# A change to a kernel

A Trainium2 kernel in raw Bass. Each change is traced through the code before it is run; then its result is given, and at the end why.

## The inputs

From the reference program:

~~~python
kernel_name = 'mk_prb_d1_jaxref_r4_e9b5a7'
_drawn_inputs = setup_inputs
def setup_inputs(seed: int=0):
    np.random.seed(seed)
    _w = jnp.asarray
    def _L0_attn_setup():
        import jax, jax.numpy as jnp
        import numpy as np
        D_MODEL = 256
        N_HEAD = 16
        SEQ = 512
        BATCH = 2
        key = jax.random.key(seed)
        x = jax.random.normal(key, (BATCH, SEQ, D_MODEL), dtype=jnp.float32)
        return {'x': x}
    _L0_attn_in = _L0_attn_setup()
    def _L0_ffn_setup():
        import jax, jax.numpy as jnp
        import numpy as np
        LORA_DIM = 16
        LORA_TOKEN_INDEX = 1
        B, S, D, H = (4, 512, 256, 1024)
        key = jax.random.key(seed)
        ks = jax.random.split(key, 6)
        x = jax.random.normal(ks[0], (B, S, D), dtype=jnp.float32)
        W1 = jax.random.normal(ks[1], (H, D), dtype=jnp.float32) * 0.02
        b1 = jnp.zeros((H,), dtype=jnp.float32)
        W2 = jax.random.normal(ks[2], (D, H), dtype=jnp.float32) * 0.02
        b2 = jnp.zeros((D,), dtype=jnp.float32)
        scale = jnp.asarray(0.001, dtype=jnp.float32)
        return {'x': x, 'W1': W1, 'b1': b1, 'W2': W2, 'b2': b2, 'scale': scale}
    _L0_ffn_in = _L0_ffn_setup()
    _d = {'L0_attn_x': _L0_attn_in['x'], 'L0_ffn_W1': _L0_ffn_in['W1'], 'L0_ffn_b1': _L0_ffn_in['b1'], 'L0_ffn_W2': _L0_ffn_in['W2'], 'L0_ffn_b2': _L0_ffn_in['b2'], 'L0_ffn_scale': _L0_ffn_in['scale']}
    _x0 = _d['L0_attn_x']
    _d['L0_attn_x'] = jax.random.normal(jax.random.fold_in(jax.random.key(seed), 1), (8, 1024, 256), dtype=_x0.dtype)
    del _x0
    return _d
def setup_inputs(seed=0):
    import zlib
    import numpy as np
    out = dict(_drawn_inputs(seed))
    spreads = {'L0_ffn_b1': (0.0, 0.313), 'L0_ffn_b2': (0.0, 0.1)}
    factors = {}
    for name, (base, spread) in spreads.items():
        noise = np.random.default_rng([zlib.crc32(name.encode()), seed]).standard_normal(out[name].shape)
        drawn = base * np.exp(spread * noise) if base else spread * noise
        out[name] = jnp.asarray(drawn.astype(out[name].dtype))
    for name, factor in factors.items():
        out[name] = (out[name] * factor).astype(out[name].dtype)
    return out
~~~

## The kernel

This version passes the check below.

~~~python
from contextlib import ExitStack
import concourse.bass as bass
from concourse import mybir
FP32 = mybir.dt.float32
FP32R = mybir.dt.float32r
FP16 = mybir.dt.float16
I32 = mybir.dt.int32
ALU = mybir.AluOpType
ACT = mybir.ActivationFunctionType
B, S, D, HID = 8, 1024, 256, 1024
P = 128
HEADS, HD = 16, 16
NT = S // P
DT = D // P
MT = HID // P
BANK = 512
GH = 4
GROUPS = HEADS // GH
VW = 32
QSCALE = 1024.0
EXP_SCALE = HD ** -0.5 / QSCALE ** 2
EPS = 1e-5
CHUNK = 512
NLORA = 4
SLOTS = [
    [(0, 0, 512)],
    [(1, 128, 384), (3, 384, 128)],
    [(0, 512, 512)],
    [(2, 256, 256), (6, 768, 256)],
    [(1, 512, 512)],
    [(4, 512, 512)],
    [(2, 512, 512)],
    [(5, 640, 384), (7, 896, 128)],
    [(3, 512, 512)],
]
NS = len(SLOTS)
HALF0_DONE = 4
SLOTS_SEQ = NS * GROUPS
LEAD = 2
RING = 3
assert all(sum(n for _, _, n in segs) == BANK for segs in SLOTS)
assert sum(n for segs in SLOTS for _, _, n in segs) == sum(S - P * kb for kb in range(NT))
def columns(slot):
    at = 0
    for kb, q0, n in SLOTS[slot]:
        yield kb, q0, n, at, q0 == kb * P
        at += n
DIAG = [any(c[4] for c in columns(i)) for i in range(NS)]
DIAG_BEFORE = [sum(DIAG[:i]) for i in range(NS + 1)]
DIAG_GROUP = DIAG_BEFORE[NS]
def masks_until(slot):
    return slot // NS * DIAG_GROUP + DIAG_BEFORE[slot % NS]
TILES_0, TILES = 2 * LEAD, 2 * SLOTS_SEQ
MASKS_0, MASKS = masks_until(LEAD), DIAG_GROUP * GROUPS
FFN_CHUNKS = S // CHUNK
XT_USES = 4
TB = CHUNK // P
USES_0 = XT_USES
USES = FFN_CHUNKS * (MT + TB) + 2 * GROUPS + XT_USES
GELUS = FFN_CHUNKS * MT
STACK_DMAS = 1 + GH
STORE_DMAS = 3
HEAD_ROWS = 4 * HD
CONST_DMAS = 3
CHAIN = 53
CHAIN_0 = 20
def attention_ffn(nc, x, w1t, w2t, b1, b2, scale, out):
    ctx = ExitStack()
    with ctx:
        def sb(name, shape, dt=FP32):
            return ctx.enter_context(nc.sbuf_tensor(name, shape, dt))
        def pb(name, shape):
            return ctx.enter_context(nc.psum_tensor(name, shape, FP32))
        def sem(name):
            return ctx.enter_context(nc.semaphore(name))
        k_dram = nc.dram_tensor("k_dram", [B, HEADS, HD, 2, S], FP16, kind="Internal").ap()
        q_dram = nc.dram_tensor("q_dram", [B, HEADS, HD, 2, 2, S], FP16, kind="Internal").ap()
        even_dram = nc.dram_tensor("even_dram", [B, 2 * NLORA, D], FP32, kind="Internal").ap()
        q_stack = sb("q_stack", [P, 2, 2, S], FP16)
        k_stack = sb("k_stack", [P, 2, GH, S], FP16)
        probs = sb("probs", [P, RING, GH, BANK])
        v_ones = sb("v_ones", [P, NT, HEADS, VW])
        xn = sb("xn", [P, NT, D])
        xt_w2 = sb("xt_w2", [P, DT * S])
        xt = xt_w2[:, :].rearrange("p (t s) -> p t s", t=DT)
        w2 = xt_w2[:, :].rearrange("p (t o) -> p t o", t=MT)
        w1 = sb("w1", [P, DT, HID])
        xt_hi = sb("xt_hi", [P, DT, S], FP32R)
        xt_lo = sb("xt_lo", [P, DT, S], FP32R)
        xt_pair = sb("xt_pair", [P, 2, DT, S], FP16)
        w1_hi = sb("w1_hi", [P, DT, HID], FP32R)
        w1_lo = sb("w1_lo", [P, DT, HID], FP32R)
        w2_hi = sb("w2_hi", [P, MT, D], FP32R)
        w2_lo = sb("w2_lo", [P, MT, D], FP32R)
        gelu = sb("gelu", [P, 2, CHUNK])
        g_hi = sb("g_hi", [P, MT, CHUNK], FP32R)
        g_lo = sb("g_lo", [P, MT, CHUNK], FP32R)
        even = sb("even", [P, 2 * NLORA, D])
        odd = sb("odd", [P, DT, 2 * NLORA])
        acc = sb("acc", [P, NT, D])
        o_sb = sb("o_sb", [P, 2, BANK])
        rden = sb("rden", [P, TB, GH, 1])
        o_norm = sb("o_norm", [P, TB, GH * HD])
        stats = sb("stats", [P, NT, 6])
        mean_var = sb("mean_var", [P, NT, 2])
        var_eps = sb("var_eps", [P, NT, 1])
        rstd = sb("rstd", [P, NT, 1])
        newton = sb("newton", [P, NT, 1])
        ident = sb("ident", [P, P])
        b1_sb = sb("b1_sb", [P, MT])
        b2_sb = sb("b2_sb", [P, D])
        scale_sb = sb("scale_sb", [P, 1])
        scores = pb("scores", [P, 2, 2 * BANK])
        o_ps = pb("o_ps", [P, 2, BANK])
        work = pb("work", [P, 2, BANK])
        consts_in = sem("consts_in")
        b1_in = sem("b1_in")
        ident_zero, ident_made = sem("ident_zero"), sem("ident_made")
        stack_zeroed, v_ones_made = sem("stack_zeroed"), sem("v_ones_made")
        x_in = [sem("x_in0"), sem("x_in1")]
        acc_in, w1_in, w2_in = sem("acc_in"), sem("w1_in"), sem("w2_in")
        stacks_in = [sem("stacks_in0"), sem("stacks_in1")]
        even_out, even_in, out_stored = sem("even_out"), sem("even_in"), sem("out_stored")
        pair_out = [sem(f"pair_out{t}") for t in range(DT)]
        scores_ready, exp_done, masked, pv_done = sem("scores_ready"), sem("exp_done"), sem("masked"), sem("pv_done")
        o_evac = [sem("o_evac0"), sem("o_evac1")]
        work_ready = sem("work_ready")
        work_free = [sem("work_free0"), sem("work_free1")]
        g_split = sem("g_split")
        w1_ready, w2_ready = sem("w1_ready"), sem("w2_ready")
        xn_ready, pair_ready, xt_split, v_ready = sem("xn_ready"), sem("pair_ready"), sem("xt_split"), sem("v_ready")
        acc_done = sem("acc_done")
        chain = sem("chain")
        block = ctx.enter_context(nc.Block())
        def over_sequences(eng, sequence):
            with eng.Fori(0, B - 1) as b:
                sequence(b, False)
            sequence(B - 1, True)
        def worked_out(eng, value):
            return value if isinstance(value, int) else eng.to_reg(value)
        @block.sync
        def _(sp):
            def load_x(b):
                for half in range(2):
                    blocks = slice(NT // 2 * half, NT // 2 * (half + 1))
                    sp.dma_start(xn[:, blocks, :], x[b, :, :].rearrange("(t p) d -> p t d", p=P)[:, blocks, :])\
                      .then_inc(x_in[half], 16)
            def load_acc(b, half):
                blocks = slice(TB * half, TB * (half + 1))
                sp.dma_start(acc[:, blocks, :], x[b, :, :].rearrange("(t p) d -> p t d", p=P)[:, blocks, :])\
                  .then_inc(acc_in, 16)
            def store_acc(b, half):
                blocks = slice(TB * half, TB * (half + 1))
                sp.wait_ge(acc_done, 2 * b + half + 1)
                sp.dma_start(out[b, :, :].rearrange("(t p) d -> p t d", p=P)[:, blocks, :], acc[:, blocks, :])\
                  .then_inc(out_stored, 16)
            def load_w1():
                sp.dma_start(w1[:, :, :], w1t.rearrange("(t p) h -> p t h", p=P)).then_inc(w1_in, 16)
            def load_w2():
                sp.dma_start(w2, w2t.rearrange("(t p) o -> p t o", p=P)).then_inc(w2_in, 16)
            def exchange_even(b):
                sp.dma_start(even_dram[b, :, :], xn[1:1 + 4 * NLORA:2, 0, :]).then_inc(even_out, 16)
                sp.wait_ge(even_out, 16 * b + 16)
                sp.dma_start(even[:, :, :], even_dram[b, :, :].partition_broadcast(P)).then_inc(even_in, 16)
            def store_pair(b, t):
                heads = slice(HEADS // DT * t, HEADS // DT * (t + 1))
                sp.dma_start(k_dram[b, heads, :, :, :].rearrange("h c a s -> (h c) a s"),
                             xt_pair[:, :, t, :]).then_inc(pair_out[t], 16)
                for half in range(2):
                    sp.dma_start(q_dram[b, heads, :, :, half, :].rearrange("h c a s -> (h c) a s"),
                                 xt_pair[:, half, t, :].unsqueeze(1).broadcast_to([P, 2, S])).then_inc(pair_out[t], 16)
            def load_stacks(b, g):
                sp.dma_start(q_stack[:, g % 2, :, :],
                             q_dram[b, GH * g:GH * (g + 1), :, :, :, :].rearrange("(u h) c a e s -> (h c a e) u s", h=2))\
                  .then_inc(stacks_in[g % 2], 16)
                for j in range(GH):
                    sp.dma_start(k_stack[HEAD_ROWS * (j % 2):HEAD_ROWS * (j % 2 + 1), g % 2, j, :],
                                 k_dram[b, GH * g + j, :, :, :].rearrange("c a s -> (c a) s").unsqueeze(1)
                                 .broadcast_to([2 * HD, 2, S])).then_inc(stacks_in[g % 2], 16)
            load_x(0)
            sp.dma_start(scale_sb[:, :], scale.partition_broadcast(P)).then_inc(consts_in, 16)
            sp.dma_start(b2_sb[:, :], b2.partition_broadcast(P)).then_inc(consts_in, 16)
            sp.dma_start(b1_sb[:, :], b1).then_inc(b1_in, 16)
            load_w1()
            sp.wait_ge(xn_ready, 1)
            exchange_even(0)
            sp.wait_ge(pair_ready, 1)
            store_pair(0, 0)
            sp.wait_ge(pair_out[0], 16 * STORE_DMAS)
            sp.wait_ge(stack_zeroed, 1)
            load_stacks(0, 0)
            load_stacks(0, 1)
            for t in range(1, DT):
                sp.wait_ge(pair_ready, t + 1)
                store_pair(0, t)
            sp.wait_ge(xt_split, 1)
            load_w2()
            for half in range(2):
                load_acc(0, half)
            for t in range(1, DT):
                sp.wait_ge(pair_out[t], 16 * STORE_DMAS)
            def sequence(b, last):
                if not last:
                    sp.wait_ge(v_ready, GROUPS * b + GROUPS)
                    load_x(b + 1)
                sp.wait_ge(scores_ready, TILES * b + 2 * NS)
                load_stacks(b, 2)
                if not last:
                    used, normed = worked_out(sp, b + 1), worked_out(sp, b + 2)
                    sp.wait_ge(w2_ready, used)
                    sp.wait_ge(xn_ready, normed)
                    exchange_even(b + 1)
                    load_w1()
                sp.wait_ge(scores_ready, TILES * b + 4 * NS)
                load_stacks(b, 3)
                if not last:
                    stored, scored = worked_out(sp, 16 * STORE_DMAS * b + 32 * STORE_DMAS), worked_out(sp, TILES * b + 6 * NS)
                    for t in range(DT):
                        sp.wait_ge(pair_ready, DT * b + DT + t + 1)
                        store_pair(b + 1, t)
                    for t in range(DT):
                        sp.wait_ge(pair_out[t], stored)
                    sp.wait_ge(scores_ready, scored)
                    load_stacks(b + 1, 0)
                    sp.wait_ge(xt_split, b + 2)
                    load_w2()
                    sp.wait_ge(scores_ready, TILES * b + TILES + 1)
                    load_stacks(b + 1, 1)
                for half in range(2):
                    store_acc(b, half)
                    if not last:
                        sp.wait_ge(out_stored, 32 * b + 16 * half + 16)
                        load_acc(b + 1, half)
            over_sequences(sp, sequence)
            sp.wait_ge(out_stored, 32 * B)
        @block.gpsimd
        def _(pool):
            pool.memset(k_stack[:, :, :, :].rearrange("p a h s -> p (a h s)").bitcast(FP32), 0.0).then_inc(stack_zeroed, 1)
            pool.memset(ident[:, :], 0.0).then_inc(ident_zero, 1)
            pool.memset(v_ones[:, :, :, HD:HD + 1], 1.0)
            pool.memset(v_ones[:, :, :, HD + 1:VW], 0.0).then_inc(v_ones_made, 1)
            pool.wait_ge(ident_zero, 1)
            pool.affine_select(out=ident[:, :], in_=ident[:, :], compare_op=ALU.not_equal, fill=1.0, base=0,
                               pattern=[[-1, P]], channel_multiplier=1).then_inc(ident_made, 1)
            def mask(b, slot):
                i = slot % NS
                if not DIAG[i]:
                    return
                exps = worked_out(pool, TILES * b + 2 * slot + 2)
                pool.wait_ge(ident_made, 1)
                pool.wait_ge(exp_done, exps)
                for _, _, _, at, diagonal in columns(i):
                    if diagonal:
                        blk = probs[:, slot % RING, :, at:at + P]
                        last = pool.affine_select(out=blk, in_=blk, compare_op=ALU.is_ge, fill=0.0, base=0,
                                                  pattern=[[0, GH], [1, P]], channel_multiplier=-1)
                last.then_inc(masked, 1)
            for slot in range(LEAD):
                mask(0, slot)
            def sequence(b, last):
                for slot in range(LEAD, SLOTS_SEQ if last else SLOTS_SEQ + LEAD):
                    mask(b, slot)
            over_sequences(pool, sequence)
        @block.scalar
        def _(act):
            def exps(b, slot):
                for half in range(2):
                    act.wait_ge(scores_ready, TILES * b + 2 * slot + half + 1)
                    act.activation(probs[:, slot % RING, 2 * half:2 * half + 2, :].rearrange("p h q -> p (h q)"),
                                   scores[:, half, :], ACT.Exp, scale=EXP_SCALE).then_inc(exp_done, 1)
            def gelus(b, c):
                for m in range(MT):
                    use = use_of(b, "ffn1", c, m)
                    act.wait_ge(work_ready, USES_0 + USES * b + use + 1)
                    if m >= 2:
                        act.wait_ge(g_split, GELUS * b + MT * c + m - 1)
                    act.activation(gelu[:, m % 2, :], work[:, use % 2, :], ACT.Gelu,
                                   bias=b1_sb[:, m:m + 1]).then_inc(work_free[use % 2], 1)
            for slot in range(LEAD):
                exps(0, slot)
            act.wait_ge(b1_in, 16)
            def sequence(b, last):
                for slot in range(SLOTS_SEQ):
                    if not last or slot + LEAD < SLOTS_SEQ:
                        exps(b, slot + LEAD)
                    if slot in FFN1_AFTER:
                        gelus(b, FFN1_AFTER.index(slot))
            over_sequences(act, sequence)
        @block.tensor
        def _(pe):
            def bank_for(b, use):
                pe.wait_ge(work_free[use % 2], (USES_0 + USES * b) // 2 + use // 2 if isinstance(b, int)
                           else b * (USES // 2) + USES_0 // 2 + use // 2)
                return use % 2
            def score_tile(b, slot, half):
                g, i = slot // NS % GROUPS, slot % NS
                if i == 0 and half == 0:
                    loads = 16 * STACK_DMAS * (slot // NS // 2 + 1)
                    pe.wait_ge(stacks_in[g % 2], 2 * 16 * STACK_DMAS * b + loads)
                for j in (2 * half, 2 * half + 1):
                    for kb, q0, n, at, _ in columns(i):
                        last = pe.matmul(scores[:, half, (j % 2) * BANK + at:(j % 2) * BANK + at + n],
                                         k_stack[:, g % 2, j, kb * P:(kb + 1) * P],
                                         q_stack[:, g % 2, j // 2, q0:q0 + n], start=at == 0, stop=True,
                                         skip_group_check=True)
                last.then_inc(scores_ready, 1)
            def times_v(b, slot):
                g, i = slot // NS, slot % NS
                if i == 0:
                    pe.wait_ge(v_ready, GROUPS * b + g + 1)
                pe.wait_ge(exp_done, TILES * b + 2 * slot + 2)
                if DIAG[i]:
                    pe.wait_ge(masked, MASKS * b + masks_until(slot + 1))
                for kb, q0, n, at, _ in columns(i):
                    half = q0 // BANK
                    if kb == 0 and g:
                        pe.wait_ge(o_evac[half], GROUPS * b + g)
                    for j in range(GH):
                        last = pe.matmul(o_ps[VW * j:VW * (j + 1), half, q0 % BANK:q0 % BANK + n],
                                         v_ones[:, kb, GH * g + j, :], probs[:, slot % RING, j, at:at + n],
                                         start=kb == 0, stop=True, skip_group_check=True)
                last.then_inc(pv_done, 1)
            def ffn1(b, c):
                tok = slice(CHUNK * c, CHUNK * (c + 1))
                if c == 0:
                    pe.wait_ge(w1_ready, b + 1)
                    pe.wait_ge(xt_split, b + 1)
                for m in range(MT):
                    hid = slice(P * m, P * (m + 1))
                    bank = bank_for(b, use_of(b, "ffn1", c, m))
                    passes = [(w, xx, t) for t in range(DT) for w, xx in ((w1_hi, xt_hi), (w1_hi, xt_lo), (w1_lo, xt_hi))]
                    for n, (w, xx, t) in enumerate(passes):
                        last = pe.matmul(work[:, bank, :], w[:, t, hid], xx[:, t, tok],
                                         start=n == 0, stop=n == len(passes) - 1)
                    last.then_inc(work_ready, 1)
            def ffn2(b, c, tb):
                if tb == 0:
                    pe.wait_ge(w2_ready, b + 1)
                    pe.wait_ge(g_split, GELUS * b + MT * (c + 1))
                tok = slice(P * tb, P * (tb + 1))
                bank = bank_for(b, use_of(b, "ffn2", c, tb))
                passes = [(gg, w, m) for m in range(MT) for gg, w in ((g_hi, w2_hi), (g_hi, w2_lo), (g_lo, w2_hi))]
                for n, (gg, w, m) in enumerate(passes):
                    last = pe.matmul(work[:, bank, 0:D], gg[:, m, tok], w[:, m, :],
                                     start=n == 0, stop=n == len(passes) - 1)
                last.then_inc(work_ready, 1)
            def transpose_o(b, g, half):
                pe.wait_ge(o_evac[half], GROUPS * b + g + 1)
                bank = bank_for(b, use_of(b, "o", g, half))
                for t in range(TB):
                    last = pe.transpose(work[:, bank, P * t:P * (t + 1)], o_sb[:, half, P * t:P * (t + 1)], ident[:, :])
                last.then_inc(work_ready, 1)
            def transpose_xn(b, u):
                if isinstance(b, int) and b < 0:
                    bank = u % 2
                    if u >= 2:
                        pe.wait_ge(work_free[bank], u // 2)
                    pe.wait_ge(xn_ready, 1)
                else:
                    bank = bank_for(b, use_of(b, "xn", u))
                    pe.wait_ge(xn_ready, b + 2)
                for t in range(BANK // P):
                    last = pe.transpose(work[:, bank, P * t:P * (t + 1)],
                                        xn[:, 4 * (u % 2) + t, P * (u // 2):P * (u // 2 + 1)], ident[:, :])
                last.then_inc(work_ready, 1)
            pe.wait_ge(ident_made, 1)
            for u in range(XT_USES):
                transpose_xn(-1, u)
            for slot in range(LEAD):
                for half in range(2):
                    if slot:
                        pe.wait_ge(exp_done, 2 * slot + half - 1)
                    score_tile(0, slot, half)
            def sequence(b, last):
                for slot in range(SLOTS_SEQ):
                    ahead = slot + LEAD if not last or slot + LEAD < SLOTS_SEQ else None
                    for half in range(2):
                        if ahead is not None:
                            pe.wait_ge(exp_done, TILES * b + 2 * ahead + half - 1)
                            score_tile(b, ahead, half)
                        if half == (slot in FFN1_AFTER):
                            times_v(b, slot)
                    for what, *arg in EXTRAS[slot]:
                        if what == "ffn1":
                            ffn1(b, *arg)
                        elif what == "ffn2":
                            ffn2(b, *arg)
                        elif what == "o":
                            transpose_o(b, *arg)
                        elif not last:
                            transpose_xn(b, *arg)
            over_sequences(pe, sequence)
        @block.vector
        def _(dve):
            steps = [0]
            def link(base, ins):
                steps[0] += 1
                ins.then_inc(chain, 1)
                dve.wait_ge(chain, base + steps[0])
            def ln_stats(base, b):
                for t in range(NT):
                    if t % (NT // 2) == 0:
                        dve.wait_ge(x_in[t // (NT // 2)], 16 * b + 16)
                    ins = dve.bn_stats(stats[:, t, :], xn[:, t, :])
                steps[0] += 1
                ins.then_inc(chain, 1)
                count = worked_out(dve, base + steps[0])
                dve.wait_ge(v_ones_made, 1)
                dve.wait_ge(chain, count)
                for t in range(NT):
                    ins = dve.bn_aggr(mean_var[:, t, :], stats[:, t, :])
                link(base, ins)
            def ln_rstd(base):
                link(base, dve.tensor_scalar(var_eps[:, :, :], mean_var[:, :, 1:2], EPS, None, ALU.add))
                link(base, dve.tensor_scalar(newton[:, :, :].bitcast(I32), var_eps[:, :, :].bitcast(I32), 1, None,
                                             ALU.logical_shift_right))
                link(base, dve.tensor_scalar(rstd[:, :, :].bitcast(I32), newton[:, :, :].bitcast(I32), -1.0,
                                             float(0x5F3759DF), ALU.mult, ALU.add))
                for _ in range(3):
                    link(base, dve.scalar_tensor_tensor(newton[:, :, :], rstd[:, :, :], -0.5, rstd[:, :, :], ALU.mult, ALU.mult))
                    link(base, dve.tensor_tensor(newton[:, :, :], newton[:, :, :], var_eps[:, :, :], ALU.mult))
                    link(base, dve.scalar_tensor_tensor(rstd[:, :, :], newton[:, :, :], 1.5, rstd[:, :, :], ALU.add, ALU.mult))
            def ln_apply():
                for t in range(NT):
                    ins = dve.tensor_scalar(xn[:, t, :], xn[:, t, :], mean_var[:, t, 0:1], rstd[:, t, :],
                                            ALU.subtract, ALU.mult)
                ins.then_inc(xn_ready, 1)
            def evac_xt(ready, u, bank):
                dve.wait_ge(work_ready, ready)
                dve.tensor_copy(xt[:, u // 2, BANK * (u % 2):BANK * (u % 2 + 1)], work[:, bank, :])\
                   .then_inc(work_free[bank], 1)
            def split_pair(base, b, t, free):
                dve.wait_ge(work_free[1], free)
                dve.wait_ge(work_free[0], free)
                if not (isinstance(b, int) and b == 0):
                    dve.wait_ge(pair_out[t], 16 * STORE_DMAS * b)
                link(base, dve.tensor_scalar(xt_pair[:, 0, t, :], xt[:, t, :], QSCALE, None, ALU.mult))
                dve.scalar_tensor_tensor(xt_pair[:, 1, t, :], xt[:, t, :], QSCALE, xt_pair[:, 0, t, :],
                                         ALU.mult, ALU.subtract).then_inc(pair_ready, 1)
            def split(base, hi, lo, full, done):
                link(base, dve.tensor_copy(hi, full))
                dve.tensor_tensor(lo, full, hi.bitcast(FP32), ALU.subtract).then_inc(done, 1)
            def scale_odd(base):
                rows = xt[:, :, 2:2 + 4 * NLORA:2]
                link(base, dve.tensor_scalar(odd[:, :, :], rows, scale_sb[:, 0:1], None, ALU.mult))
            def split_xt(base):
                split(base, xt_hi[:, :, :], xt_lo[:, :, :], xt, xt_split)
            def copy_v(g):
                dve.tensor_copy(v_ones[:, :, GH * g:GH * (g + 1), 0:HD],
                                xn[:, :, GH * HD * g:GH * HD * (g + 1)].rearrange("p t (h d) -> p t h d", h=GH))\
                   .then_inc(v_ready, 1)
            def add_m1(base, b):
                dve.wait_ge(w1_in, 16 * b + 16)
                dve.wait_ge(even_in, 16 * b + 16)
                for t in range(DT):
                    for i in range(NLORA):
                        part = w1[:, t, D * i:D * (i + 1)]
                        ins = dve.scalar_tensor_tensor(part, even[:, i, :], odd[:, t, i:i + 1], part, ALU.mult, ALU.add)
                link(base, ins)
                split(base, w1_hi[:, :, :], w1_lo[:, :, :], w1[:, :, :], w1_ready)
            def add_m2(base, b):
                dve.wait_ge(w2_in, 16 * b + 16)
                step = HID // D
                cols = D // NLORA
                w2_v = w2.rearrange("p (c t) o -> p c t o", t=DT)
                for t in range(DT):
                    for i in range(NLORA):
                        part = w2_v[:, :, t, cols * i:cols * (i + 1)]
                        ins = dve.scalar_tensor_tensor(
                            part, even[:, NLORA + i, :].rearrange("p (a c) -> p c a", c=step),
                            odd[:, t, NLORA + i:NLORA + i + 1], part, ALU.mult, ALU.add)
                link(base, ins)
                split(base, w2_hi[:, :, :], w2_lo[:, :, :], w2, w2_ready)
            def evac_o(b, g, half):
                slots = NS * g + (HALF0_DONE if half == 0 else NS)
                dve.wait_ge(pv_done, SLOTS_SEQ * b + slots)
                dve.tensor_copy(o_sb[:, half, :], o_ps[:, half, :]).then_inc(o_evac[half], 1)
            def add_o(base, b, g, half):
                use = use_of(b, "o", g, half)
                dve.wait_ge(work_ready, USES_0 + USES * b + use + 1)
                o_t = work[:, use % 2, :].rearrange("p (t h c) -> p t h c", t=TB, h=GH)
                link(base, dve.reciprocal(rden[:, :, :, :], o_t[:, :, :, HD:HD + 1]))
                norm = o_norm[:, :, :].rearrange("p t (h c) -> p t h c", h=GH)
                ins = dve.tensor_tensor(norm, o_t[:, :, :, 0:HD], rden[:, :, :, :].broadcast_to([P, TB, GH, HD]), ALU.mult)
                ins.then_inc(work_free[use % 2], 1)
                dve.wait_ge(work_free[use % 2], freed(b, use))
                part = acc[:, TB * half:TB * (half + 1), GH * HD * g:GH * HD * (g + 1)]
                return dve.tensor_tensor(part, part, o_norm[:, :, :], ALU.add)
            def freed(b, use):
                return b * (USES // 2) + (USES_0 // 2 + use // 2 + 1)
            def split_gelu(base, b, c):
                for m in range(MT):
                    use = use_of(b, "ffn1", c, m)
                    dve.wait_ge(work_free[use % 2], freed(b, use))
                    split(base, g_hi[:, m, :], g_lo[:, m, :], gelu[:, m % 2, :], g_split)
            def add_ffn(b, c, tb):
                use = use_of(b, "ffn2", c, tb)
                dve.wait_ge(work_ready, USES_0 + USES * b + use + 1)
                part = acc[:, TB * c + tb, :]
                dve.tensor_tensor(part, part, work[:, use % 2, 0:D], ALU.add).then_inc(work_free[use % 2], 1)
                dve.wait_ge(work_free[use % 2], freed(b, use))
            ln_stats(0, 0)
            ln_rstd(0)
            ln_apply()
            for u in range(XT_USES):
                evac_xt(u + 1, u, u % 2)
                if u % 2:
                    split_pair(0, 0, u // 2, u // 2 + 1)
            dve.wait_ge(xn_ready, 1)
            for g in range(GROUPS):
                copy_v(g)
            dve.wait_ge(consts_in, 32)
            scale_odd(0)
            split_xt(0)
            add_m1(0, 0)
            assert steps[0] == CHAIN_0, steps[0]
            def sequence(b, last):
                steps[0] = 0
                base = CHAIN_0 + CHAIN * b
                dve.wait_ge(xt_split, b + 1)
                add_m2(base, b)
                for slot in range(SLOTS_SEQ):
                    g, i = slot // NS, slot % NS
                    if i == HALF0_DONE - 1:
                        evac_o(b, g, 0)
                    if i == NS - 1:
                        evac_o(b, g, 1)
                    if slot == SLOTS_SEQ - 1 and not last:
                        copy_v(GROUPS - 1)
                    for what, *arg in EXTRAS[slot]:
                        if what == "ffn1":
                            split_gelu(base, b, *arg)
                        elif what == "ffn2":
                            add_ffn(b, *arg)
                        elif what == "o":
                            total = add_o(base, b, *arg)
                            if arg[0] == GROUPS - 1:
                                total.then_inc(acc_done, 1)
                            else:
                                link(base, total)
                        elif not last:
                            use = use_of(b, "xn", *arg)
                            evac_xt(USES_0 + USES * b + use + 1, *arg, use % 2)
                            if arg[0] % 2:
                                split_pair(base, b + 1, arg[0] // 2, freed(b, use))
                                if arg[0] == XT_USES - 1:
                                    scale_odd(base)
                    if slot == ADD_B2:
                        dve.wait_ge(acc_in, 32 * b + 32)
                        link(base, dve.tensor_tensor(acc[:, :, :], acc[:, :, :],
                                                     b2_sb[:, :].unsqueeze(1).broadcast_to([P, NT, D]), ALU.add))
                    if not last:
                        if slot == LN_STATS:
                            ln_stats(base, b + 1)
                        if slot == LN_RSTD:
                            ln_rstd(base)
                        if slot == LN_APPLY:
                            ln_apply()
                        if slot == SPLIT_XT:
                            split_xt(base)
                        if slot == ADD_M1:
                            add_m1(base, b + 1)
                        if slot == COPY_V:
                            for gg in range(GROUPS - 1):
                                copy_v(gg)
                assert last or steps[0] == CHAIN, steps[0]
            over_sequences(dve, sequence)
FFN1_AFTER = [4, 23]
FFN2_AFTER = [[5, 9, 13, 17], [24, 28, 31, 35]]
EXTRAS = [[] for _ in range(SLOTS_SEQ)]
for _g in range(GROUPS):
    EXTRAS[NS * _g + 6].append(("o", _g, 0))
    EXTRAS[min(NS * (_g + 1), SLOTS_SEQ - 1)].append(("o", _g, 1))
for _c, _s in enumerate(FFN1_AFTER):
    EXTRAS[_s].append(("ffn1", _c))
    for _t, _after in enumerate(FFN2_AFTER[_c]):
        EXTRAS[_after].insert(0 if _after == SLOTS_SEQ - 1 else len(EXTRAS[_after]), ("ffn2", _c, _t))
for _u in range(XT_USES):
    EXTRAS[2 * NS + 1 + _u].append(("xn", _u))
ADD_B2 = 4
LN_STATS, LN_RSTD, LN_APPLY = NS + 2, NS + 4, NS + 6
SPLIT_XT, ADD_M1, COPY_V = 25, 29, 32
assert SPLIT_XT > FFN1_AFTER[-1]
def _uses():
    order = []
    for extras in EXTRAS:
        for what, *arg in extras:
            order += [("ffn1", *arg, m) for m in range(MT)] if what == "ffn1" else [(what, *arg)]
    return order
USE = {last: {key: n for n, key in enumerate(k for k in _uses() if not (last and k[0] == "xn"))} for last in (False, True)}
assert len(USE[False]) == USES and USES % 2 == 0 and USES_0 % 2 == 0
def use_of(b, *key):
    return USE[isinstance(b, int) and b == B - 1][key]
def kernel(**inputs):
    import numpy as np
    import concourse.bacc as bacc
    from concourse.bass_utils import run_bass_kernel_spmd
    nc = bacc.Bacc("TRN2", target_bir_lowering=False, num_devices=1)
    arrays = {
        "x": np.ascontiguousarray(inputs["L0_attn_x"]),
        "w1t": np.ascontiguousarray(np.transpose(inputs["L0_ffn_W1"])),
        "w2t": np.ascontiguousarray(np.transpose(inputs["L0_ffn_W2"])),
        "b1": np.ascontiguousarray(np.transpose(np.reshape(inputs["L0_ffn_b1"], (MT, P)))),
        "b2": np.reshape(inputs["L0_ffn_b2"], (D,)),
        "scale": np.reshape(inputs["L0_ffn_scale"], (1,)),
    }
    args = [nc.dram_tensor(n, a.shape, mybir.dt.from_np(a.dtype), kind="ExternalInput").ap() for n, a in arrays.items()]
    args.append(nc.dram_tensor("out", (B, S, D), FP32, kind="ExternalOutput").ap())
    attention_ffn(nc, *args)
    r = run_bass_kernel_spmd(nc, [arrays], core_ids=[0])
    return r.results[0]["out"]
~~~

## The check

Each version is built for the chip and then run in the instruction-level simulator with its race detector on. The run must end, and the outputs must be finite and agree with the reference within bounds. A version can fail by a data race, a semaphore race, a deadlock, NaN or inf, wrong values, a read of memory that it has not written, or a refusal by the build. The simulator fills memory that was never written with NaN and refuses most reads of bytes that still belong to an earlier tile. The race detector takes semaphore waits and drains, with what follows from them, as order. Queue order serves between TensorE's matmuls and transposes, except in the row-tile case below; on another engine it does not order a compute instruction's write after an earlier compute instruction's read, whatever the distance. It also counts as data races, when nothing orders them, two engines on one PSUM bank and 32-partition quadrant, reads included; two matmuls from different row tiles of one tiling mode into one bank and quadrant; and two Pool instructions in which different Q7 cores both read or both write the same 16 partitions, the cores being counted from each operand's start partition. A wait on an engine's compute instruction covers its earlier compute instructions. Most reads of SBUF or PSUM bytes last written under another tensor's name are refused, padding included.

## Change 1, to the kernel above

~~~diff
--- before.py
+++ after.py
@@ -333,17 +333,19 @@
                         last = pe.matmul(work[:, bank, :], w[:, t, hid], xx[:, t, tok],
                                          start=n == 0, stop=n == len(passes) - 1)
                     last.then_inc(work_ready, 1)
-            def ffn2(b, c, tb):
-                if tb == 0:
+            def ffn2(b, c, tb, part):
+                if tb == 0 and part == 0:
                     pe.wait_ge(w2_ready, b + 1)
                     pe.wait_ge(g_split, GELUS * b + MT * (c + 1))
                 tok = slice(P * tb, P * (tb + 1))
-                bank = bank_for(b, use_of(b, "ffn2", c, tb))
+                bank = bank_for(b, use_of(b, "ffn2", c, tb)) if part == 0 else use_of(b, "ffn2", c, tb) % 2
                 passes = [(gg, w, m) for m in range(MT) for gg, w in ((g_hi, w2_hi), (g_hi, w2_lo), (g_lo, w2_hi))]
-                for n, (gg, w, m) in enumerate(passes):
+                for n in range(len(passes) // 2 * part, len(passes) // 2 * (part + 1)):
+                    gg, w, m = passes[n]
                     last = pe.matmul(work[:, bank, 0:D], gg[:, m, tok], w[:, m, :],
                                      start=n == 0, stop=n == len(passes) - 1)
-                last.then_inc(work_ready, 1)
+                if part == 1:
+                    last.then_inc(work_ready, 1)
             def transpose_o(b, g, half):
                 pe.wait_ge(o_evac[half], GROUPS * b + g + 1)
                 bank = bank_for(b, use_of(b, "o", g, half))
@@ -531,7 +533,8 @@
                         if what == "ffn1":
                             split_gelu(base, b, *arg)
                         elif what == "ffn2":
-                            add_ffn(b, *arg)
+                            if arg[2] == 1:
+                                add_ffn(b, *arg[:2])
                         elif what == "o":
                             total = add_o(base, b, *arg)
                             if arg[0] == GROUPS - 1:
@@ -565,8 +568,8 @@
                                 copy_v(gg)
                 assert last or steps[0] == CHAIN, steps[0]
             over_sequences(dve, sequence)
-FFN1_AFTER = [4, 23]
-FFN2_AFTER = [[5, 9, 13, 17], [24, 28, 31, 35]]
+FFN1_AFTER = [3, 21]
+FFN2_AFTER = [[4, 6, 8, 10, 12, 14, 17, 19], [22, 24, 26, 28, 30, 32, 34, 35]]
 EXTRAS = [[] for _ in range(SLOTS_SEQ)]
 for _g in range(GROUPS):
     EXTRAS[NS * _g + 6].append(("o", _g, 0))
@@ -574,18 +577,21 @@
 for _c, _s in enumerate(FFN1_AFTER):
     EXTRAS[_s].append(("ffn1", _c))
     for _t, _after in enumerate(FFN2_AFTER[_c]):
-        EXTRAS[_after].insert(0 if _after == SLOTS_SEQ - 1 else len(EXTRAS[_after]), ("ffn2", _c, _t))
+        EXTRAS[_after].insert(0 if _after == SLOTS_SEQ - 1 else len(EXTRAS[_after]), ("ffn2", _c, _t // 2, _t % 2))
 for _u in range(XT_USES):
-    EXTRAS[2 * NS + 1 + _u].append(("xn", _u))
-ADD_B2 = 4
-LN_STATS, LN_RSTD, LN_APPLY = NS + 2, NS + 4, NS + 6
-SPLIT_XT, ADD_M1, COPY_V = 25, 29, 32
+    EXTRAS[(15, 16, 17, 18)[_u]].append(("xn", _u))
+ADD_B2 = 3
+LN_STATS, LN_RSTD, LN_APPLY = 8, 10, 12
+SPLIT_XT, ADD_M1, COPY_V = 23, 27, 32
 assert SPLIT_XT > FFN1_AFTER[-1]
 def _uses():
     order = []
     for extras in EXTRAS:
         for what, *arg in extras:
-            order += [("ffn1", *arg, m) for m in range(MT)] if what == "ffn1" else [(what, *arg)]
+            if what == "ffn1":
+                order += [(what, *arg, m) for m in range(MT)]
+            elif what != "ffn2" or arg[2] == 0:
+                order.append((what, *arg[:2]))
     return order
 USE = {last: {key: n for n, key in enumerate(k for k in _uses() if not (last and k[0] == "xn"))} for last in (False, True)}
 assert len(USE[False]) == USES and USES % 2 == 0 and USES_0 % 2 == 0
~~~

### Trace

1. The hunks, in order.
 - `ffn2` gains `part`: 24 passes become 12 and 12. Both waits and `bank_for` move to part 0; part 1 takes the bank from `use_of(...) % 2`. `work_ready` rises only after part 1. Touches `work`, `work_free`, `work_ready`.
 - DVE: `add_ffn` runs only at the part 1 entry.
 - `FFN1_AFTER` 4, 23 becomes 3, 21; `FFN2_AFTER` gets eight entries per chunk.
 - EXTRAS entries carry `(_t // 2, _t % 2)`; xn moves to 15, 16, 17, 18.
 - `ADD_B2`, the LN steps, `SPLIT_XT` and `ADD_M1` move earlier.
 - `_uses` counts an ffn2 tile once, at part 0.

2. Split accumulation. `len(passes)` is 8 * 3 = 24. Part 0 covers n = 0..11 and part 1 n = 12..23. `start=n == 0` fires only in part 0 and `stop` only at n = 23. The sum is complete provided that no other matmul with a start flag enters that bank between the parts. The Trainium skill's PSUM page says that a first matmul clears the written-bits of the whole bank, so what lies between the parts matters.

3. Use numbers. `o` entries stand at 9g+6 (6, 15, 24, 33) and at 9, 18, 27, 35. Insertion order within a slot is o, then ffn, then xn, with the slot-35 ffn2 entry placed first. For b not last:
 - slot 3: ffn1(0), uses 0..7
 - slot 4: ffn2(0,0,0), use 8
 - slot 6: o(0,0) use 9, then ffn2(0,0,1)
 - slot 8: ffn2(0,1,0) use 10
 - slot 9: o(0,1) use 11
 - slot 10: ffn2(0,1,1)
 - slot 12: ffn2(0,2,0) use 12; slot 14: its part 1
 - slot 15: o(1,0) use 13, xn0 use 14
 - slot 16: xn1 use 15
 - slot 17: ffn2(0,3,0) use 16, xn2 use 17
 - slot 18: o(1,1) use 18, xn3 use 19
 - slot 19: ffn2(0,3,1), part 1 of use 16.
 The total is 16 + 8 + 8 + 4 = 36 = USES, so the assert holds.

4. First trip: is the out-of-order `work_ready` a problem at uses 8 and 9? Prologue 4 plus ffn1 8 gives 12. Part 0 adds nothing, o(0,0) brings it to 13, part 1 to 14. DVE at slot 6 runs `add_o` with a wait of `USES_0 + USES * b + use + 1` = 14. PE reaches part 1 in the same slot and part 1 has no wait, so 14 arrives. `add_ffn` then needs 13, already met, with both results finished. Use 9 is on bank 1 and use 8 on bank 0, so the open group is not disturbed. This pair closes.

5. Slots 8 to 10. DVE sits at slot 9 for 4 + 11 + 1 = 16, which needs part 1 at PE slot 10. Does PE need DVE before then? In `times_v(9)`, kb 0 wants `o_evac[0] >= 1`, given at DVE slot 3. `o_evac[1] >= 1` for `transpose_o(0, 0, 1)` comes from `evac_o` at DVE slot 8. `bank_for` for use 11 wants `work_free[1] >= 2 + 5 = 7`: two prologue frees plus uses 1, 3, 5, 7, 9, which is 7. ACT has finished its first gelus. Slot 10 needs only exp and mask values. This pair closes too, and uses 10 and 11 are on different banks.

6. Other moved constants before slot 17, b = 0. `ADD_B2` at slot 3 waits `acc_in >= 32`, from two prologue loads. The gelus at slot 3: PE runs `times_v(3)` before ffn1 because `half == (slot in FFN1_AFTER)` selects half 1, and DVE's `evac_o` wants `pv_done >= 4`, which is that slot. `ln_stats` at slot 8 waits `x_in >= 32`; SP issues `load_x(1)` after `v_ready >= 4`, met in the prologue. `ln_apply` at 12 raises `xn_ready` to 2, before xn0 at 15. `xt` is overwritten from slot 15, after `add_m2` split w2 at the sequence start, with many own-chain waits in between. No stop appears here.

7. Use 12 has parts at slots 12 and 14 with nothing between. Uses 13 to 15 at slots 15 and 16: `work_ready` goes 17 after use 12, then 18, 19, 20. DVE's wait at xn1 is 4 + 15 + 1 = 20, met. `split_pair` waits both banks at `freed(b, 15)` = 0 + (2 + 7 + 1) = 10. Bank 0: 2 + uses 0, 2, ..., 14 (8) = 10. Bank 1: 2 + uses 1, ..., 15 (8) = 10. Both are met.

8. Middle trip, slots 17 to 19: three uses lie between the halves of use 16. Can PE reach part 1?
 - PE slot 17, part 0 of use 16: `bank_for` wants `work_free[0] >= 2 + 8 = 10`, met. It writes bank 0 and leaves `work_ready` at 20.
 - PE, xn2, use 17, bank 1: wants `work_free[1] >= 10`, met. `work_ready` becomes 21.
 - PE slot 18, o(1,1), use 18, bank 0: `pe.wait_ge(work_free[use % 2], ... USES_0 // 2 + use // 2)` wants 2 + 9 = 11.
 The eleventh release of bank 0 is the one for use 16. It comes only from `add_ffn(b, 0, 3)`, which DVE runs at slot 19 under `if arg[2] == 1`, after PE's part 1 at slot 19. Part 1 is queued behind the very wait for 11.

9. Could another increment supply the 11? Bank 0 is released by even uses only: ACT for ffn1, DVE for the rest. Use 18 comes later than the wait and use 20 later still. DVE itself is at slot 17 in `evac_xt(USES_0 + USES * b + use + 1, ...)`, needing `work_ready >= 22`, while PE has given 21. The twenty-second would be from o(1,1), behind PE's wait. PE's order is its program order; the skill's TensorE page reorders only LDWEIGHTS, and a queued wait stalls the stream. Neither side can move.

10. Does this hold on every schedule? The counts have no timing in them, and b = 0 is a non-last sequence inside `Fori`, so xn entries are present. The other engines then stall as well: ACT wants later scores, Pool later exps, SP `scores_ready` marks beyond the stuck point.

11. Remaining places, briefly. Chunk 1 pairs 22/24, 26/28, 30/32 and 34/35 have at most one use between the halves: o(2,0) at 24, o(2,1) at 27, none, none. Those alone would be harmless. `steps` is unchanged, since `add_ffn` never links, so CHAIN = 53 still holds. The new slices of `passes` alter no operand shape.

12. Weighing. Up to slot 16 of the first sequence every count closes, and the bank held open across slots 4 to 6 and 8 to 10 is clean. At slots 17 and 18 PE waits for bank 0 to be freed, the free waits for part 1, and part 1 stands behind PE's wait. The stop is certain and comes before bank 0 could be overwritten, so wrong sums cannot appear first. The forecast is a deadlock in the first sequence.

Verdict before the run: it deadlocks (chance of passing: 2 in 100).

### Result

The version deadlocked.

~~~text
DeadlockException: Deadlock detected!
simulate(): machine quiescent with 17 timeline(s) still parked — deadlock:
  Core 0: PE waits for ACT, ACT waits for PE.
  The program has branches, so an instruction said to be still to come may never run.
  Core 0: PE is stuck at I-1776 (Matmult, kernel.py:353): work_free0 (Sem125) is 10 and must be >= 11. ACT I-584 (Activation, kernel.py:277) adds 1 on each pass of its loop, and ACT is stuck in that loop at I-756; 33 more instructions would add to it.
  Core 0: A
~~~

## Trying a fix

Step 8 found it: PE at I-1776 is o(1,1), use 18, where `work_free0` stays 10, short of 11. The repair needs use 16's split clear of further uses. Parts 17/19 also leave `split_pair` at xn3 wanting the unreleased tile; xn3 must keep an odd use.

~~~diff
--- before.py
+++ after.py
@@ -570,5 +570,5 @@
             over_sequences(dve, sequence)
 FFN1_AFTER = [3, 21]
-FFN2_AFTER = [[4, 6, 8, 10, 12, 14, 17, 19], [22, 24, 26, 28, 30, 32, 34, 35]]
+FFN2_AFTER = [[4, 6, 8, 10, 12, 14, 18, 19], [22, 24, 26, 28, 30, 32, 34, 35]]
 EXTRAS = [[] for _ in range(SLOTS_SEQ)]
 for _g in range(GROUPS):
@@ -580,5 +580,5 @@
         EXTRAS[_after].insert(0 if _after == SLOTS_SEQ - 1 else len(EXTRAS[_after]), ("ffn2", _c, _t // 2, _t % 2))
 for _u in range(XT_USES):
-    EXTRAS[(15, 16, 17, 18)[_u]].append(("xn", _u))
+    EXTRAS[(15, 16, 17, 17)[_u]].append(("xn", _u))
 ADD_B2 = 3
 LN_STATS, LN_RSTD, LN_APPLY = 8, 10, 12
~~~

xn2 and xn3 become uses 16 and 17, o(1,1) use 18, and the split tile use 19, with nothing between its parts. `split_pair` then wants 11 on both banks, and both reach 11 before any tile opens. Later splits enclose at most one use, on the other bank; the 36 uses and 53 chain steps stay. The main risk is a race from the earlier LN or split slots, which the deadlock hid; passing is likely. Chance of passing: 82 in 100.

The patched version passed the check.

The run confirms that the patched schedule finishes with correct values and no race; it was not run on a chip. The patch cures the fault and adds no wait. It gives up the slot between the last chunk-0 tile's halves and xn3's own slot. The forecast's "before any tile opens" is false: three split tiles have opened and closed by then, and of chunk 0's four only use 19 is unopened. Its "needs use 16's split clear of further uses" is too strict: one use of the other bank between the halves is harmless if nothing there waits for the open tile's release, as use 9 within use 8 shows. Nor did the deadlock hide all the earlier slots: the LN steps at 8, 10 and 12 of the first sequence had run by then, while `SPLIT_XT` at 23 and `ADD_M1` at 27 had not. `split_pair` still takes one count for both banks, so xn1 and xn3 stay tied to odd uses.

## Why change 1 failed

The rule, from the code: a bank's release, or work that the release depends on, must not be queued behind a wait for that release on the same in-order engine. Before the change all 24 passes of a tile followed one `bank_for` and ended in `work_ready`, so PE never waited for another use inside a tile. A chip would hang too, since the semaphore counts do not depend on timing.

The trace in hindsight. Steps 8 and 9 decided it. The message bears out PE's wait, 10 against 11; its printed part names ACT, not DVE, as what would add, and that the eleventh release is `add_ffn`'s on DVE follows from the use numbers. Step 6 is false in one reason: PE runs `times_v(3)` before ffn1 "because `half == (slot in FFN1_AFTER)` selects half 1". The EXTRAS loop follows both halves, so `times_v` precedes ffn1 for either value. Step 10 is false about SP: PE has already issued the score tiles up to slot 20 (`scores_ready` 42), so SP passes its wait for 36 and stalls at `pair_ready` >= 4, which `split_pair` at xn3 would raise. The result settles that the first sequence gets through slot 16. The trace did not mention the further stall behind this one: at o(1,1) `add_o` would want bank 0 at 12 before `add_ffn` at slot 19, and so would `split_pair` at xn3 after it. No run reached it, and the patched version avoids it.

To carry over. When an accumulation over a rotating PSUM bank is split across schedule slots, number the bank uses between its halves and check that no wait of the issuing engine there depends, directly or through another engine's count, on what the second half must bring. Recheck every wait that assumed a fixed bank parity after the order moves.
